# A change to a kernel

A Trainium2 kernel in Tile for eight cores. Each change is traced through the code before it is run; then its result is given, and at the end why.

## The inputs

From the reference program:

~~~python
kernel_name = 'mk_seq_postln_d1_jaxref_r8_a51fd0'
~~~

The reference program's inputs, by name, type and shape, before any split over the cores:

~~~text
L0_attn_x: bfloat16 [4, 1024, 128]
L0_attn_w_aq: bfloat16 [128, 8, 128]
L0_attn_w_ak: bfloat16 [128, 8, 128]
L0_attn_w_av: bfloat16 [128, 8, 128]
L0_attn_w_ao: bfloat16 [8, 128, 128]
L0_ffn_w1_w: bfloat16 [512, 128]
L0_ffn_w1_s: bfloat16 [512]
L0_ffn_w2_w: bfloat16 [512, 128]
L0_ffn_w2_s: bfloat16 [512]
L0_ffn_h1_w: bfloat16 [512, 512]
L0_ffn_h1_s: bfloat16 [512]
L0_ffn_h2_w: bfloat16 [512, 512]
L0_ffn_h2_s: bfloat16 [512]
L0_ffn_w3_w: bfloat16 [128, 512]
L0_ffn_w3_s: bfloat16 [128]
~~~

## The kernel

This version passes the check below.

~~~python
import numpy as np
import ml_dtypes
from contextlib import ExitStack
import concourse.bass as bass
from concourse import mybir
from concourse.libnrt import (
    PhysicalAddress,
    get_dma_mask_from_physical,
    logical_to_physical_core_id,
)
F32 = mybir.dt.float32
BF16 = mybir.dt.bfloat16
ACT = mybir.ActivationFunctionType
ALU = mybir.AluOpType
ENG = mybir.EngineType
NH = 4
T = 1024
EPS = 1e-5
ALL = ("core_a", "core_b", "hbm")
CHUNKS = {"W": (0, 4), "U": (4, 2), "V": (6, 2)}
def input_shard_spec():
    spec = {
        "L0_attn_x": (("core_a", "core_b"), None, None),
        "L0_attn_w_aq": (None, "hbm", None),
        "L0_attn_w_ak": (None, "hbm", None),
        "L0_attn_w_av": (None, "hbm", None),
        "L0_attn_w_ao": ("hbm", None, None),
    }
    for n in ("w1", "w2", "h1", "h2", "w3"):
        spec[f"L0_ffn_{n}_w"] = (ALL, None)
        spec[f"L0_ffn_{n}_s"] = (ALL,)
    return spec
ORDER = """
xp0:P weok:D xe0:A weoq:D rm_q100:P rm_q000:P re_q100:A rm_k001:P re_q000:D rm_k101:P re_k001:A
rm_q001:P rt_q000:D rm_k000:P re_k101:A rm_q101:P rt_k001:D xh:G re_q001:A xp1:P re_q101:A vp:P
rt_q001:D re_k000:A rt_k101:D vpe:A rm_k100:P wsc:D ra_q00:G xe1:A vq:P re_k100:A vqe:D rm_q110:P
rm_q111:P rs_q00:G re_q110:A rm_k110:P rt_k000:D vm5:P re_q111:A vm1:P rt_q110:D ve5:A ra_k00:G vm7:P
rt_q111:D ve1:A rs_k00:D re_k110:A rs_q11:G ra_q11:D ve7:A S_W00:P rt_k100:D S_W02:P rt_q101:D
E_W00:A ra_k10:G rm_k011:P vm0:P rs_k10:D vm3:P ve0:A rt_q100:D rm_q010:P M_W0:G S_W01:P E_W02:A
re_q010:D re_k011:A S_U11:P ve3:D ra_q10:G E_W01:A rm_k010:P rt_k011:D vm6:P vm2:P E_U11:A rt_q010:D
rs_q10:G S_V12:P ve2:D rm_q011:P re_k010:A S_U12:P ve6:D E_V12:A rt_k010:D V_W012:P E_U12:A wp:P
R_W012:D ra_k01:G rt_k110:D S_W10:P re_q011:A N_W012:D S_V11:P we:D E_W10:A rs_k01:G rm_k111:P
V_W010:P rt_q011:D vm4:P re_k111:A M_W1:G V_W000:P E_V11:A ra_q01:D S_W11:P ve4:D V_W002:P wg:G
E_W11:A rs_q01:D S_W12:P R_W002:D R_W010:D N_W010:D E_W12:A S_U02:P N_W002:D rt_k111:D A_W002:G
S_U01:P E_U02:A R_W000:D V_W100:P N_W000:D V_W102:P A_W012:D E_U01:A A_W000:G rs_k11:D S_U00:P
ra_k11:D V_W112:P A_W010:G R_W100:D E_U00:A R_W102:D N_W100:D V_W110:P R_W112:D S_U10:P A_W100:D
N_W102:A M_U0:G N_W112:D S_V02:P E_U10:A A_W102:D V_U000:P R_W110:D A_W112:D E_V02:A M_U1:G N_W110:D
S_V01:P R_U000:D A_W110:D N_U000:D S_V03:P X_W:G E_V01:A A_U000:D V_U010:P E_V03:A S_V00:P R_U010:D
N_U010:D V_U110:P E_V00:A A_U010:D fWin:P R_U110:D M_V0:G S_V13:P N_U110:A fWLb1:D fWLb0:D fWLg1:D
S_V10:P fWLg0:D E_V13:A fWLv:D V_V010:P fWLr:G E_V10:A fWy1:D V_U100:P fWy0:D R_V010:D gtab:A M_V1:G
N_V010:D fWt:P V_V000:P R_U100:D fWyt:D N_U100:D A_U100:G fWa0:P R_V000:D N_V000:D fWa2:P A_U110:G
fWth00:A A_V000:D V_V110:P fWth20:A fWs100:D X_U:G A_V010:G fWs120:D V_V100:P fWs200:D R_V100:D
fUin:P fWs220:D N_V100:A fULb0:D A_V100:G fWh0:P R_V110:D fULg0:D N_V110:A fULv:D fULr:G A_V110:D
fUy0:D X_V:G fUt:P fWg0:A fUyt:D fUa0:P fVin:P fWh1:P fUth00:A fVLb0:D fVLg0:D fUs100:D fVLv:D
fUs200:D fVLr:G fVy0:D fUh0:P fWg1:A fVt:P fWo:P fUg0:A fVyt:D fVa0:P fWz:D fUh1:P fWMb1:D fVth01:A
fWMb0:D fVth00:A fWMg1:D fVs101:D fVs100:D fUg1:A fWMg0:D fVs201:D fWMv:D fVs200:D fUo:P fWMr:G
fVh0:P fUz:D fWfin0:D fVk0:P fWfin1:D fUMb0:D gat0:G fVg00:A fUMg0:D fUMv:D fVg01:A fVh1:P fUMr:G
fVk1:P fUfin0:D fVg10:A fVg11:A fVo:P fVz:D fVMb0:D fVMg0:D fVMv:D fVMr:G fVfin0:D gat1:G
"""
def _tables():
    pos = np.arange(T, dtype=np.float64)
    freq = np.power(10000.0, -np.arange(64, dtype=np.float64) / 64)
    ang = freq[:, None] * pos[None, :]
    cos = np.cos(ang)
    sin = np.sin(ang)
    tab = np.zeros((128, 2, 2, 512), np.float64)
    for half in range(2):
        for row in (0, 64):
            tab[row : row + 64, half, 0] = cos[:, half * 512 : half * 512 + 512]
            tab[row : row + 64, half, 1] = sin[:, half * 512 : half * 512 + 512]
    pair = np.zeros((128, 2, 128))
    for r in range(8):
        for a in range(16):
            pair[r * 16 + a, 0, (r // 2) * 16 + a] = 1
            pair[r * 16 + a, 1, 64 + (r // 2) * 16 + a] = 1
    small = np.concatenate([np.eye(128), pair.reshape(128, 256)], axis=1)
    bf = ml_dtypes.bfloat16
    return np.ascontiguousarray(tab.reshape(128, 2048)).astype(bf), small.astype(bf)
def _score_tiles(q0, nq):
    tiles = []
    cur, width = [], 0
    off = [(J, max(0, J + 1 - q0)) for J in range(q0 + nq - 1)]
    for J, i0 in sorted(off, key=lambda p: p[1]):
        w = (nq - i0) * 128
        for t in tiles:
            if t[1] + w <= 512:
                t[0].append((J, i0, nq - i0, t[1]))
                t[1] += w
                break
        else:
            tiles.append([[(J, i0, nq - i0, 0)], w])
    diag = [(q0 + i, i, 1, i * 128) for i in range(nq)]
    if nq * 128 + tiles[-1][1] <= 512:
        short = tiles.pop()
        tiles.append([diag + [(J, i0, n, c + nq * 128) for J, i0, n, c in short[0]], nq * 128 + short[1]])
    else:
        tiles.append([diag, nq * 128])
    return tiles[-1:] + tiles[:-1]
def kernel(tc, ins, outs):
    nc = tc.nc
    out = outs[0]
    x = ins["L0_attn_x"]
    tab_np, small_np = _tables()
    tab_d = nc.inline_tensor(tab_np, name="rope_tab")
    small_d = nc.inline_tensor(small_np, name="small_tab")
    V, G = nc.vector, nc.gpsimd
    es = ExitStack()
    with es:
        const = es.enter_context(tc.tile_pool(name="const", bufs=1))
        work = es.enter_context(tc.tile_pool(name="work", bufs=2))
        dram = es.enter_context(tc.tile_pool(name="dram", bufs=1, space=bass.MemoryType.DRAM))
        ps_s = es.enter_context(tc.tile_pool(name="ps_s", bufs=2, space=bass.MemoryType.PSUM))
        ps_r = es.enter_context(tc.tile_pool(name="ps_r", bufs=4, space=bass.MemoryType.PSUM))
        rx, snd, fin, gat = {}, {}, {}, {}
        for c, (q0, nq) in CHUNKS.items():
            rx[c] = const.tile([128, nq, 128], BF16, name=f"rx{c}")
            snd[c] = const.tile([128, nq, 128], BF16, name=f"snd{c}")
        for g in range(2):
            fin[g] = const.tile([128, 2, 128], BF16, name=f"fin{g}")
            gat[g] = dram.tile([4, 512, 128], BF16, name=f"gat{g}")
        wmine = const.tile([128, 704], BF16, name="wmine")
        wall = const.tile([128, 8, 704], BF16, name="wall")
        cc = es.enter_context(
            tc.collective(
                replica_groups=[list(range(8))],
                shared_outs=[*(t[:] for t in rx.values()), *(t[:] for t in gat.values()), wall[:]],
                sems=6,
            )
        )
        sem_rx = dict(zip("WUV", cc.sems[0:3]))
        sem_gat = cc.sems[3:5]
        sem_w = cc.sems[5]
        small = const.tile([128, 384], BF16, name="small")
        tab = const.tile([128, 2, 2, 512], BF16, name="tab")
        xn = const.tile([128, 8, 128], BF16, name="xn")
        wq = const.tile([128, 512], BF16, name="wq")
        wk = const.tile([128, 512], BF16, name="wk")
        wv = const.tile([128, 512], BF16, name="wv")
        wo = const.tile([128, 4, 128], BF16, name="wo")
        w12 = const.tile([128, 128], BF16, name="w12")
        h12 = const.tile([128, 512], BF16, name="h12")
        w3n = const.tile([16, 512], BF16, name="w3n")
        s12 = const.tile([128, 1], BF16, name="s12")
        sh12 = const.tile([128, 1], BF16, name="sh12")
        s3 = const.tile([16, 1], BF16, name="s3")
        ident = small[:, 0:128]
        xr = x[0].rearrange("(k p) m -> p k m", p=128)
        col = lambda n: ins[f"L0_ffn_{n}_s"][:].rearrange("(p o) -> p o", o=1)
        nc.sync.dma_start(out=xn[:, 0:4], in_=xr[:, 0:4])
        nc.scalar.dma_start(out=small[:, 0:128], in_=small_d[:, 0:128])
        nc.sync.dma_start(out=wk[:], in_=ins["L0_attn_w_ak"][:].rearrange("m h d -> m (h d)"))
        nc.scalar.dma_start(out=wq[:], in_=ins["L0_attn_w_aq"][:].rearrange("m h d -> m (h d)"))
        nc.sync.dma_start(out=tab[:, 0], in_=tab_d[:, 0:1024])
        nc.sync.dma_start(out=wv[:], in_=ins["L0_attn_w_av"][:].rearrange("m h d -> m (h d)"))
        nc.sync.dma_start(out=wo[:], in_=ins["L0_attn_w_ao"][:].rearrange("h d m -> d h m"))
        nc.sync.dma_start(out=xn[:, 4:8], in_=xr[:, 4:8])
        nc.sync.dma_start(out=tab[:, 1], in_=tab_d[:, 1024:2048])
        nc.sync.dma_start(out=h12[0:64], in_=ins["L0_ffn_h1_w"][:])
        nc.sync.dma_start(out=h12[64:128], in_=ins["L0_ffn_h2_w"][:])
        nc.sync.dma_start(out=w12[0:64], in_=ins["L0_ffn_w1_w"][:])
        nc.sync.dma_start(out=w12[64:128], in_=ins["L0_ffn_w2_w"][:])
        nc.sync.dma_start(out=w3n[:], in_=ins["L0_ffn_w3_w"][:])
        nc.sync.dma_start(out=small[:, 128:384], in_=small_d[:, 128:384])
        warm = const.tile([128, 512], BF16, name="warm")
        V.memset(warm[:], 0.0)
        warm_f = const.tile([128, 1], F32, name="warm_f")
        nc.scalar.activation(out=warm_f[:], in_=warm[:, 0:1], func=ACT.Exp)
        mhalf = const.tile([128, 2, 1], F32, name="mhalf")
        G.memset(mhalf[:], -0.5)
        vp = const.tile([128, 8, 4, 130], BF16, name="vp")
        G.memset(vp[:, :, :, 128:130], 1.0)
        with nc.allow_non_contiguous_dma(reason="small scale vectors"):
            G.dma_start(out=s12[0:64], in_=col("w1"))
            G.dma_start(out=s12[64:128], in_=col("w2"))
            G.dma_start(out=sh12[0:64], in_=col("h1"))
            G.dma_start(out=sh12[64:128], in_=col("h2"))
            G.dma_start(out=s3[:], in_=col("w3"))
        xT = const.tile([128, 1024], BF16, name="xT")
        rot = {
            kind: [const.tile([128, 2, 1024], BF16, name=f"{kind}r{p}") for p in range(2)] for kind in "qk"
        }
        wraw = {"q": wq, "k": wk}
        weo = {kind: const.tile([128, 2, 2, 2, 64], BF16, name=f"weo{kind}") for kind in "kq"}
        wvT = const.tile([128, 512], BF16, name="wvT")
        wvo = const.tile([128, 512], BF16, name="wvo")
        w12s = const.tile([128, 128], BF16, name="w12s")
        h12s = const.tile([128, 512], BF16, name="h12s")
        w3s = const.tile([16, 512], BF16, name="w3s")
        wallv = wall[:].rearrange("p R (j n) -> p n (R j)", j=16)
        acc = {c: const.tile([128, nq, 128], F32, name=f"acc{c}") for c, (q0, nq) in CHUNKS.items()}
        engs = {"D": V, "G": G}
        steps = {}
        def step(name):
            def reg(fn):
                steps[name] = fn
            return reg
        def psum(tag, shape, dt, name):
            return (ps_s if tag == "s" else ps_r).tile(shape, dt, name=name, tag=tag)
        def evac(e, out, in_):
            if e == "A":
                nc.scalar.copy(out=out, in_=in_)
            else:
                engs[e].tensor_copy(out, in_)
        S = {}
        def warmup(n):
            pt = psum("s", [128, 1024], F32, "pwarm")
            for _ in range(n):
                nc.tensor.matmul(pt[:, 0:512], lhsT=warm[:, 0:128], rhs=warm[:], start=True, stop=True)
        xh = const.tile([128, 8, 128], BF16, name="xh")
        @step("xh")
        def _(e):
            if e == "A":
                nc.scalar.activation(out=xh[:], in_=xn[:], func=ACT.Copy, scale=0.5)
            else:
                engs[e].tensor_scalar(out=xh[:], in0=xn[:], scalar1=0.5, scalar2=None, op0=ALU.mult)
        for kind in "kq":
            @step(f"weo{kind}")
            def _(e, kind=kind):
                w5 = wraw[kind][:].rearrange("m (p hh eo d) -> m p eo hh d", p=2, hh=2, eo=2)
                for p in range(2):
                    V.tensor_copy(weo[kind][:, p], w5[:, p])
        for hf in range(2):
            @step(f"xp{hf}")
            def _(e, hf=hf):
                S["xp", hf] = psum("r", [128, 512], BF16, "pt")
                for k in range(4):
                    nc.tensor.transpose(S["xp", hf][:, k * 128 : k * 128 + 128], xn[:, hf * 4 + k, :], ident)
            @step(f"xe{hf}")
            def _(e, hf=hf):
                evac(e, xT[:, hf * 512 : hf * 512 + 512], S["xp", hf][:])
        @step("vp")
        def _(e):
            S["vp"] = psum("r", [128, 512], BF16, "pt")
            for h in range(4):
                nc.tensor.transpose(S["vp"][:, h * 128 : h * 128 + 128], wv[:, h * 128 : h * 128 + 128], ident)
        @step("vpe")
        def _(e):
            evac(e, wvT[:], S["vp"][:])
        @step("vq")
        def _(e):
            S["vq"] = psum("r", [128, 512], F32, "pw")
            for h in range(4):
                sl = slice(h * 128, h * 128 + 128)
                nc.tensor.matmul(S["vq"][:, sl], lhsT=wvT[:, sl], rhs=wo[:, h, :], start=True, stop=True)
        @step("vqe")
        def _(e):
            evac(e, wvo[:], S["vq"][:])
        def rope(kind, p, hf):
            n = f"{kind}{p}{hf}"
            cols = slice(hf * 512, hf * 512 + 512)
            ab = const.tile([128, 2, 512], BF16, name=f"ab{n}")
            L = {}
            for eo in range(2):
                @step(f"rm_{n}{eo}")
                def _(e, eo=eo):
                    L["ps", eo] = psum("r", [128, 512], F32, "pr")
                    nc.tensor.matmul(
                        L["ps", eo][:],
                        lhsT=weo[kind][:, p, eo].rearrange("m a d -> m (a d)"),
                        rhs=xT[:, cols],
                        start=True,
                        stop=True,
                    )
                @step(f"re_{n}{eo}")
                def _(e, eo=eo):
                    evac(e, ab[:, eo, :], L["ps", eo][:])
                @step(f"rt_{n}{eo}")
                def _(e, eo=eo):
                    if "t" not in L:
                        L["t"] = work.tile([128, 2, 2, 512], BF16, name="ropet", bufs=4)
                    V.tensor_tensor(
                        out=L["t"][:, eo],
                        in0=ab[:, eo, :].rearrange("p (o n) -> p o n", o=1).to_broadcast([128, 2, 512]),
                        in1=tab[:, hf],
                        op=ALU.mult,
                    )
            @step(f"rs_{n}")
            def _(e):
                t = L["t"]
                engs[e].tensor_tensor(out=rot[kind][p][:, 0, cols], in0=t[:, 0, 0], in1=t[:, 1, 1], op=ALU.subtract)
            @step(f"ra_{n}")
            def _(e):
                t = L["t"]
                engs[e].tensor_tensor(out=rot[kind][p][:, 1, cols], in0=t[:, 1, 0], in1=t[:, 0, 1], op=ALU.add)
        for kind in "kq":
            for p in range(2):
                for hf in range(2):
                    rope(kind, p, hf)
        for k in range(8):
            @step(f"vm{k}")
            def _(e, k=k):
                S["vm", k] = psum("r", [128, 512], F32, "pvp")
                nc.tensor.matmul(S["vm", k][:], lhsT=xT[:, k * 128 : k * 128 + 128], rhs=wvo[:], start=True, stop=True)
            @step(f"ve{k}")
            def _(e, k=k):
                evac(e, vp[:, k, :, 0:128], S["vm", k][:].rearrange("p (h d) -> p h d", h=4))
        @step("wsc")
        def _(e):
            engs[e].tensor_scalar(out=w12s[:], in0=w12[:], scalar1=s12[:], scalar2=None, op0=ALU.mult)
            for dst, src, sc in ((h12s, h12, sh12), (w3s, w3n, s3)):
                engs[e].tensor_scalar(
                    out=dst[:].rearrange("p (k R j) -> p k R j", k=4, R=8),
                    in0=src[:].rearrange("p (R k j) -> p k R j", k=4, R=8),
                    scalar1=sc[:],
                    scalar2=None,
                    op0=ALU.mult,
                )
        @step("wp")
        def _(e):
            pt = S["wp"] = psum("r", [128, 704], BF16, "ptw")
            nc.tensor.transpose(pt[:, 0:128], w12s[:], ident)
            for k in range(4):
                nc.tensor.transpose(pt[:, 128 + k * 128 : 256 + k * 128], h12s[:, k * 128 : k * 128 + 128], ident)
            for k in range(4):
                nc.tensor.transpose(pt[:, 640 + k * 16 : 656 + k * 16], w3s[:, k * 128 : k * 128 + 128], small[0:16, 0:16])
        @step("we")
        def _(e):
            evac(e, wmine[:].rearrange("p (j n) -> p n j", j=16), S["wp"][:].rearrange("p (n j) -> p n j", j=16))
        @step("wg")
        def _(e):
            inc = cc.remote_dma_broadcast_einops(wall[:], wmine[:], remote_sem=sem_w, repeat="R p n -> S p R n")
            cc.wait_inc(sem_w, inc, acquire=[wall[:]])
        def w_l1(which, c):
            return wallv[:, which * 4 + c, :]
        def w_h(which, k, c):
            return wallv[:, 8 + k * 8 + which * 4 + c, :]
        def w_o(k):
            return wallv[:, 40 + k, :]
        def attn(c, p):
            q0, nq = CHUNKS[c]
            u = f"{c}{p}"
            tiles = _score_tiles(q0, nq)
            P = const.tile([128, len(tiles), 2, 512], BF16, name=f"P{u}")
            qr, kr = rot["q"][p], rot["k"][p]
            where = {}
            for n, (items, width) in enumerate(tiles):
                for J, i0, ni, o in items:
                    for i in range(ni):
                        where[J, i0 + i] = (n, o + i * 128)
                @step(f"S_{u}{n}")
                def _(e, n=n, items=items):
                    ps = S["s", u, n] = psum("s", [128, 2, 512], F32, "ps")
                    for J, i0, ni, o in items:
                        for eo in range(2):
                            for hh in range(2):
                                rows = slice(hh * 64, hh * 64 + 64)
                                qc = (q0 + i0) * 128
                                nc.tensor.matmul(
                                    ps[:, hh, o : o + ni * 128],
                                    lhsT=kr[rows, eo, J * 128 : J * 128 + 128],
                                    rhs=qr[rows, eo, qc : qc + ni * 128],
                                    start=(eo == 0),
                                    stop=(eo == 1),
                                )
                @step(f"E_{u}{n}")
                def _(e, n=n, width=width):
                    nc.scalar.activation(
                        out=P[:, n, :, 0:width], in_=S["s", u, n][:, :, 0:width], func=ACT.Exp, scale=1.0 / 128
                    )
            @step(f"M_{u}")
            def _(e):
                dg = P[:, 0, :, 0 : nq * 128].rearrange("p h (b i) -> p h b i", i=128)
                G.affine_select(
                    out=dg,
                    in_=dg,
                    pattern=[[0, 2], [0, nq], [1, 128]],
                    compare_op=ALU.is_ge,
                    fill=0.0,
                    base=0,
                    channel_multiplier=-1,
                )
            for hh in range(2):
                for i0 in range(0, nq, 2):
                    pvsteps(c, p, hh, i0, P, where)
        def pvsteps(c, p, hh, i0, P, where):
            q0, nq = CHUNKS[c]
            h = 2 * p + hh
            nm = f"{c}{p}{hh}{i0}"
            L = {}
            ac = acc[c][:, i0 : i0 + 2, :]
            @step(f"V_{nm}")
            def _(e):
                pv = L["pv"] = psum("r", [128, 2, 256], F32, "pv")
                for s in range(2):
                    last = q0 + i0 + s
                    for J in range(last + 1):
                        n, o = where[J, i0 + s]
                        nc.tensor.matmul(
                            pv[:, s, 0:129],
                            lhsT=P[:, n, hh, o : o + 128],
                            rhs=vp[:, J, h, 0:129],
                            start=(J == 0),
                            stop=(J == last),
                        )
            @step(f"R_{nm}")
            def _(e):
                L["rinv"] = work.tile([128, 2, 1], F32, name="rinv", bufs=6)
                V.reciprocal(L["rinv"][:], L["pv"][:, :, 128:129])
            @step(f"N_{nm}")
            def _(e):
                pv, rinv = L["pv"], L["rinv"]
                tmp = L["tmp"] = work.tile([128, 2, 128], F32, name="tmp", bufs=8)
                if e == "A":
                    for s in range(2):
                        nc.scalar.activation(
                            out=tmp[:, s, :], in_=pv[:, s, 0:128], func=ACT.Copy, scale=rinv[:, s, :]
                        )
                else:
                    V.tensor_tensor(
                        out=tmp[:], in0=pv[:, :, 0:128], in1=rinv[:].to_broadcast([128, 2, 128]), op=ALU.mult
                    )
            @step(f"A_{nm}")
            def _(e):
                dst = snd[c][:, i0 : i0 + 2, :] if h == 3 else ac
                prev = xh[:, q0 + i0 : q0 + i0 + 2, :] if h == 0 else ac
                engs[e].tensor_tensor(out=dst, in0=prev, in1=L["tmp"][:], op=ALU.add)
        for c in CHUNKS:
            for p in range(2):
                attn(c, p)
            @step(f"X_{c}")
            def _(e, c=c):
                inc = cc.remote_dma_broadcast_einops(
                    rx[c][:], snd[c][:], remote_sem=sem_rx[c], rearrange="R (S a) k m -> S (R a) k m"
                )
                cc.wait_inc(sem_rx[c], inc, acquire=[rx[c][:]])
        @step("gtab")
        def _(e):
            nc.scalar.activation(out=warm_f[:], in_=warm[:, 0:1], func=ACT.Gelu)
        def layernorm(pre, post, src, dst, nt):
            L = {}
            for t in range(nt):
                @step(f"{pre}b{t}")
                def _(e, t=t):
                    st = L["st", t] = work.tile([128, 6], F32, name="st", bufs=4)
                    V.bn_stats(out=st[:], in_=src()[:, t, :])
                @step(f"{pre}g{t}")
                def _(e, t=t):
                    if "mv" not in L:
                        L["mv"] = work.tile([128, 2, 2], F32, name="mv", bufs=6)
                    V.bn_aggr(out=L["mv"][:, t, :], in_=L["st", t][:])
                @step(f"{post}{t}")
                def _(e, t=t):
                    V.tensor_scalar(
                        out=dst()[:, t, :],
                        in0=src()[:, t, :],
                        scalar1=L["mv"][:, t, 0:1],
                        scalar2=L["rs"][:, t, :],
                        op0=ALU.subtract,
                        op1=ALU.mult,
                    )
            @step(f"{pre}v")
            def _(e):
                ve = L["ve"] = work.tile([128, 2, 1], F32, name="ve", bufs=6)
                V.tensor_scalar(out=ve[:, 0:nt], in0=L["mv"][:, 0:nt, 1:2], scalar1=EPS, scalar2=None, op0=ALU.add)
            @step(f"{pre}r")
            def _(e):
                r = L["rs"] = work.tile([128, 2, 1], F32, name="rstd", bufs=6)
                G.tensor_tensor(out=r[:, 0:nt], in0=L["ve"][:, 0:nt], in1=mhalf[:, 0:nt], op=ALU.pow)
        def ffn(c):
            q0, nq = CHUNKS[c]
            nt = nq // 2
            N = nt * 128
            kk = 4 // nt
            parts = 2 if c == "V" else 1
            f = f"f{c}"
            y = const.tile([128, nt, 128], BF16, name=f"y{c}")
            yT = const.tile([128, N], BF16, name=f"yT{c}")
            hs = [const.tile([128, 4, N], BF16, name=f"h{n}{c}") for n in range(3)]
            z = const.tile([128, nt, 128], F32, name=f"z{c}")
            out_t = fin[0][:] if c == "W" else fin[1][:, "UV".index(c) : "UV".index(c) + 1, :]
            L = {}
            @step(f"{f}in")
            def _(e):
                L["p1"] = psum("r", [128, nt, 128], F32, "p1")
                rv = rx[c][:].rearrange("p (t o) m -> p t o m", o=2)
                for o in range(2):
                    nc.tensor.matmul(
                        L["p1"][:], lhsT=small[:, 128 + o * 128 : 256 + o * 128], rhs=rv[:, :, o, :], start=(o == 0), stop=(o == 1)
                    )
            layernorm(f"{f}L", f"{f}y", lambda: L["p1"], lambda: y, nt)
            @step(f"{f}t")
            def _(e):
                L["pt"] = psum("r", [128, N], BF16, "pt")
                for t in range(nt):
                    nc.tensor.transpose(L["pt"][:, t * 128 : t * 128 + 128], y[:, t, :], ident)
            @step(f"{f}yt")
            def _(e):
                evac(e, yT[:], L["pt"][:])
            for k0 in range(0, 4, kk):
                @step(f"{f}a{k0}")
                def _(e, k0=k0):
                    ab = L["ab", k0] = psum("s", [128, 2, kk, N], F32, "pab")
                    w = kk // parts
                    for h in range(parts):
                        for which in range(2):
                            for k in range(h * w, h * w + w):
                                nc.tensor.matmul(ab[:, which, k, :], lhsT=w_l1(which, k0 + k), rhs=yT[:], start=True, stop=True)
                for h in range(parts):
                    w = kk // parts
                    ks = slice(h * w, h * w + w)
                    @step(f"{f}th{k0}{h}")
                    def _(e, k0=k0, h=h, ks=ks, w=w):
                        th = L["th", k0, h] = work.tile([128, w, N], F32, name=f"th{w}")
                        nc.scalar.activation(out=th[:], in_=L["ab", k0][:, 0, ks], func=ACT.Tanh, scale=0.5)
                    @step(f"{f}s1{k0}{h}")
                    def _(e, k0=k0, h=h, ks=ks):
                        th = L["th", k0, h]
                        V.scalar_tensor_tensor(
                            out=th[:], in0=th[:], scalar=1.0, in1=L["ab", k0][:, 0, ks], op0=ALU.add, op1=ALU.mult
                        )
                    @step(f"{f}s2{k0}{h}")
                    def _(e, k0=k0, h=h, ks=ks, w=w):
                        o = k0 + h * w
                        V.scalar_tensor_tensor(
                            out=hs[0][:, o : o + w, :],
                            in0=L["th", k0, h][:],
                            scalar=0.5,
                            in1=L["ab", k0][:, 1, ks],
                            op0=ALU.mult,
                            op1=ALU.mult,
                        )
            def hidden(w, ks, first, last):
                ph = L["ph", w]
                for o in range(4):
                    for k in ks:
                        nc.tensor.matmul(
                            ph[:, o, :], lhsT=w_h(w, k, o), rhs=hs[w][:, k, :], start=first(o, k), stop=last(o, k)
                        )
            for w in range(2):
                @step(f"{f}h{w}")
                def _(e, w=w):
                    L["ph", w] = psum("s", [128, 4, N], F32, "ph")
                    if parts == 1:
                        hidden(w, range(4), lambda o, k: k == 0, lambda o, k: k == 3)
                    else:
                        hidden(w, range(2), lambda o, k: o + k == 0, lambda o, k: False)
                if parts == 1:
                    @step(f"{f}g{w}")
                    def _(e, w=w):
                        nc.scalar.activation(out=hs[w + 1][:], in_=L["ph", w][:], func=ACT.Gelu)
                else:
                    @step(f"{f}k{w}")
                    def _(e, w=w):
                        hidden(w, range(2, 4), lambda o, k: False, lambda o, k: o + k == 6)
                    for h in range(2):
                        @step(f"{f}g{w}{h}")
                        def _(e, w=w, h=h):
                            sl = slice(2 * h, 2 * h + 2)
                            nc.scalar.activation(out=hs[w + 1][:, sl], in_=L["ph", w][:, sl], func=ACT.Gelu)
            @step(f"{f}o")
            def _(e):
                L["po"] = psum("r", [128, nt, 128], F32, "po")
                for t in range(nt):
                    for k in range(4):
                        nc.tensor.matmul(
                            L["po"][:, t, :], lhsT=hs[2][:, k, t * 128 : t * 128 + 128], rhs=w_o(k), start=(k == 0), stop=(k == 3)
                        )
            @step(f"{f}z")
            def _(e):
                V.tensor_tensor(out=z[:], in0=L["po"][:], in1=y[:], op=ALU.add)
            layernorm(f"{f}M", f"{f}fin", lambda: z, lambda: out_t, nt)
        for c in CHUNKS:
            ffn(c)
        def gather(g):
            sem = sem_gat[g]
            for arm in tc.SwitchCoreId([ENG.Pool, ENG.SP]):
                r = arm.logical % 8
                dst_phys = logical_to_physical_core_id(arm.logical - r, arm.node_id_4, trn_type="TRN2")
                pa = PhysicalAddress.from_phys(dst_phys, node_id=arm.node_id_4)
                mask = get_dma_mask_from_physical(arm.pa.phys, dst_phys)
                dv = gat[g][:].rearrange("b (t o c a) m -> c o b a t m", t=2, o=2, c=8, a=16)[r]
                cc.remote_dma(
                    dv, fin[g][:], remote_sem=sem, pid=pa.pnc, routing_id=pa.rid, dma_engine_mask=mask
                )
                if r == 0:
                    total = 0
                    for rr in range(8):
                        sp = logical_to_physical_core_id(arm.logical + rr, arm.node_id_4, trn_type="TRN2")
                        total += bin(get_dma_mask_from_physical(sp, dst_phys)).count("1")
                    cc.wait_inc(sem, total, acquire=[gat[g][:]])
                    ov = out[:, g * 512 : g * 512 + 512, :].rearrange("b (s r) m -> s b (r m)", s=16)
                    iv = gat[g][:].rearrange("b (s r) m -> s b (r m)", s=16)
                    nc.sync.dma_start(out=ov, in_=iv)
        steps["gat0"] = lambda e: gather(0)
        steps["gat1"] = lambda e: gather(1)
        warmup(6)
        with tc.manual_schedule(engines={ENG.PE, ENG.Activation, ENG.DVE, ENG.Pool}):
            for item in ORDER.split():
                name, e = item.rsplit(":", 1)
                steps[name](e)
~~~

## The check

Each version is built for the chip and then run in the instruction-level simulator with its race detector on. The run must end, and the outputs must be finite and agree with the reference within bounds. A version can fail by a data race, a semaphore race, a deadlock, NaN or inf, wrong values, a read of memory that it has not written, or a refusal by the build. The simulator fills memory that was never written with NaN and refuses most reads of bytes that still belong to an earlier tile. Tile gives a tile its slot at its first write; tiles of one tag take their slots in the order in which the code first writes them, while other ready work may be reordered; a deadlock over slots is found when the kernel is built.

## Change 1, to the kernel above

~~~diff
--- before.py
+++ after.py
@@ -16,6 +16,7 @@
 NH = 4
 T = 1024
 EPS = 1e-5
+RMIN, RMAX = 1e-30, 1e26
 ALL = ("core_a", "core_b", "hbm")
 CHUNKS = {"W": (0, 4), "U": (4, 2), "V": (6, 2)}
 def input_shard_spec():
@@ -33,29 +34,31 @@
 ORDER = """
 xp0:P weok:D xe0:A weoq:D rm_q100:P rm_q000:P re_q100:A rm_k001:P re_q000:D rm_k101:P re_k001:A
 rm_q001:P rt_q000:D rm_k000:P re_k101:A rm_q101:P rt_k001:D xh:G re_q001:A xp1:P re_q101:A vp:P
-rt_q001:D re_k000:A rt_k101:D vpe:A rm_k100:P wsc:D ra_q00:G xe1:A vq:P re_k100:A vqe:D rm_q110:P
-rm_q111:P rs_q00:G re_q110:A rm_k110:P rt_k000:D vm5:P re_q111:A vm1:P rt_q110:D ve5:A ra_k00:G vm7:P
-rt_q111:D ve1:A rs_k00:D re_k110:A rs_q11:G ra_q11:D ve7:A S_W00:P rt_k100:D S_W02:P rt_q101:D
-E_W00:A ra_k10:G rm_k011:P vm0:P rs_k10:D vm3:P ve0:A rt_q100:D rm_q010:P M_W0:G S_W01:P E_W02:A
-re_q010:D re_k011:A S_U11:P ve3:D ra_q10:G E_W01:A rm_k010:P rt_k011:D vm6:P vm2:P E_U11:A rt_q010:D
-rs_q10:G S_V12:P ve2:D rm_q011:P re_k010:A S_U12:P ve6:D E_V12:A rt_k010:D V_W012:P E_U12:A wp:P
-R_W012:D ra_k01:G rt_k110:D S_W10:P re_q011:A N_W012:D S_V11:P we:D E_W10:A rs_k01:G rm_k111:P
-V_W010:P rt_q011:D vm4:P re_k111:A M_W1:G V_W000:P E_V11:A ra_q01:D S_W11:P ve4:D V_W002:P wg:G
-E_W11:A rs_q01:D S_W12:P R_W002:D R_W010:D N_W010:D E_W12:A S_U02:P N_W002:D rt_k111:D A_W002:G
-S_U01:P E_U02:A R_W000:D V_W100:P N_W000:D V_W102:P A_W012:D E_U01:A A_W000:G rs_k11:D S_U00:P
-ra_k11:D V_W112:P A_W010:G R_W100:D E_U00:A R_W102:D N_W100:D V_W110:P R_W112:D S_U10:P A_W100:D
-N_W102:A M_U0:G N_W112:D S_V02:P E_U10:A A_W102:D V_U000:P R_W110:D A_W112:D E_V02:A M_U1:G N_W110:D
-S_V01:P R_U000:D A_W110:D N_U000:D S_V03:P X_W:G E_V01:A A_U000:D V_U010:P E_V03:A S_V00:P R_U010:D
-N_U010:D V_U110:P E_V00:A A_U010:D fWin:P R_U110:D M_V0:G S_V13:P N_U110:A fWLb1:D fWLb0:D fWLg1:D
-S_V10:P fWLg0:D E_V13:A fWLv:D V_V010:P fWLr:G E_V10:A fWy1:D V_U100:P fWy0:D R_V010:D gtab:A M_V1:G
-N_V010:D fWt:P V_V000:P R_U100:D fWyt:D N_U100:D A_U100:G fWa0:P R_V000:D N_V000:D fWa2:P A_U110:G
-fWth00:A A_V000:D V_V110:P fWth20:A fWs100:D X_U:G A_V010:G fWs120:D V_V100:P fWs200:D R_V100:D
-fUin:P fWs220:D N_V100:A fULb0:D A_V100:G fWh0:P R_V110:D fULg0:D N_V110:A fULv:D fULr:G A_V110:D
-fUy0:D X_V:G fUt:P fWg0:A fUyt:D fUa0:P fVin:P fWh1:P fUth00:A fVLb0:D fVLg0:D fUs100:D fVLv:D
-fUs200:D fVLr:G fVy0:D fUh0:P fWg1:A fVt:P fWo:P fUg0:A fVyt:D fVa0:P fWz:D fUh1:P fWMb1:D fVth01:A
-fWMb0:D fVth00:A fWMg1:D fVs101:D fVs100:D fUg1:A fWMg0:D fVs201:D fWMv:D fVs200:D fUo:P fWMr:G
-fVh0:P fUz:D fWfin0:D fVk0:P fWfin1:D fUMb0:D gat0:G fVg00:A fUMg0:D fUMv:D fVg01:A fVh1:P fUMr:G
-fVk1:P fUfin0:D fVg10:A fVg11:A fVo:P fVz:D fVMb0:D fVMg0:D fVMv:D fVMr:G fVfin0:D gat1:G
+rt_q001:D re_k000:A rt_k101:D vpe:A rm_k100:P wsc:D ra_q00:G xe1:A vq:P re_k100:A vqe:D
+rm_q110:P rm_q111:P rs_q00:G re_q110:A rm_k110:P rt_k000:D vm5:P re_q111:A vm1:P rt_q110:D ve5:A
+ra_k00:G vm7:P rt_q111:D ve1:A rs_k00:D re_k110:A rs_q11:G ra_q11:D ve7:A S_W00:P rt_k100:D
+S_W02:P rt_q101:D E_W00:A ra_k10:G rm_k011:P vm0:P rs_k10:D vm3:P ve0:A rt_q100:D rm_q010:P
+M_W0:G S_W01:P E_W02:A re_q010:D re_k011:A S_U11:P ve3:D ra_q10:G E_W01:A rm_k010:P rt_k011:D
+vm6:P vm2:P E_U11:A rt_q010:D rs_q10:G S_V12:P ve2:D rm_q011:P re_k010:A S_U12:P ve6:D E_V12:A
+rt_k010:D V_W012:P E_U12:A wp:P R_W012:D ra_k01:G rt_k110:D S_W10:P re_q011:A N_W012:D S_V11:P
+we:D E_W10:A rs_k01:G rm_k111:P V_W010:P rt_q011:D vm4:P re_k111:A M_W1:G V_W000:P E_V11:A
+ra_q01:D S_W11:P ve4:D V_W002:P wg:G E_W11:A rs_q01:D S_W12:P R_W002:D R_W010:D N_W010:D E_W12:A
+S_U02:P N_W002:D rt_k111:D A_W002:G S_U01:P E_U02:A R_W000:D V_W100:P N_W000:D V_W102:P A_W012:D
+E_U01:A A_W000:G rs_k11:D S_U00:P ra_k11:D V_W112:P A_W010:G R_W100:D E_U00:A R_W102:D N_W100:D
+V_W110:P R_W112:D S_U10:P A_W100:D N_W102:A M_U0:G N_W112:D S_V02:P E_U10:A A_W102:D V_U000:P
+R_W110:D A_W112:D E_V02:A M_U1:G N_W110:D S_V01:P R_U000:D A_W110:D N_U000:D S_V03:P X_W:G
+E_V01:A A_U000:D V_U010:P E_V03:A S_V00:P R_U010:D N_U010:D V_U110:P E_V00:A A_U010:D fWin:P
+R_U110:D M_V0:G S_V13:P N_U110:A fWLb1:D fWLb0:D fWLg1:D S_V10:P fWLg0:D E_V13:A fWLv:D V_V010:P
+fWLr:G E_V10:A fWy1:D V_U100:P fWy0:D R_V010:D gtab:A M_V1:G N_V010:D fWt:P V_V000:P R_U100:D
+fWyt:D N_U100:D A_U100:G fWa0:P R_V000:D N_V000:D fWa2:P A_U110:G fWth00:A A_V000:D V_V110:P
+fWth20:A fWs100:D X_U:G A_V010:G fWs120:D V_V100:P fWs200:D R_V100:D fUin:P fWs220:D N_V100:A
+fULb0:D A_V100:G fWh0:P R_V110:D fULg0:D N_V110:A gd0:D gd1:D gdp:P gde:D fULv:D fULr:G A_V110:D
+fUy0:D X_V:G gdx:G fUt:P fWg0:A fUyt:D fUa0:P fVin:P fWh1:P fUth00:A fVLb0:D fVLg0:D fUs100:D
+fVLv:D fUs200:D fVLr:G fVy0:D fUh0:P fWg1:A fVt:P fWo:P fUg0:A fVyt:D fVa0:P fWz:D fUh1:P
+fWMb1:D fVth01:A fWMb0:D fVth00:A fWMg1:D fVs101:D fVs100:D fUg1:A fWMg0:D fVs201:D fWMv:D
+fVs200:D fUo:P fWMr:G fVh0:P fUz:D gds:D fWfin0:D fVk0:P fWfin1:D fUMb0:D gat0:G fVg00:A fUMg0:D
+fUMv:D fVg01:A fVh1:P fUMr:G fVk1:P fUfin0:D fVg10:A fVg11:A fVo:P fVz:D fVMb0:D fVMg0:D fVMv:D
+fVMr:G fVfin0:D gat1:G
 """
 def _tables():
     pos = np.arange(T, dtype=np.float64)
@@ -111,25 +114,29 @@
         dram = es.enter_context(tc.tile_pool(name="dram", bufs=1, space=bass.MemoryType.DRAM))
         ps_s = es.enter_context(tc.tile_pool(name="ps_s", bufs=2, space=bass.MemoryType.PSUM))
         ps_r = es.enter_context(tc.tile_pool(name="ps_r", bufs=4, space=bass.MemoryType.PSUM))
-        rx, snd, fin, gat = {}, {}, {}, {}
+        rx, snd, fin, gat, rx2, gat2 = {}, {}, {}, {}, {}, {}
         for c, (q0, nq) in CHUNKS.items():
             rx[c] = const.tile([128, nq, 128], BF16, name=f"rx{c}")
+            rx2[c] = const.tile([128, nq, 128], BF16, name=f"rx2{c}")
             snd[c] = const.tile([128, nq, 128], BF16, name=f"snd{c}")
         for g in range(2):
             fin[g] = const.tile([128, 2, 128], BF16, name=f"fin{g}")
             gat[g] = dram.tile([4, 512, 128], BF16, name=f"gat{g}")
+            gat2[g] = dram.tile([4, 512, 128], BF16, name=f"gat2{g}")
         wmine = const.tile([128, 704], BF16, name="wmine")
         wall = const.tile([128, 8, 704], BF16, name="wall")
+        fmine = const.tile([1, 2], BF16, name="fmine")
+        fall = const.tile([1, 8, 2], BF16, name="fall")
         cc = es.enter_context(
             tc.collective(
                 replica_groups=[list(range(8))],
-                shared_outs=[*(t[:] for t in rx.values()), *(t[:] for t in gat.values()), wall[:]],
-                sems=6,
+                shared_outs=[t[:] for t in (*rx.values(), *gat.values(), *rx2.values(), *gat2.values(), wall, fall)],
+                sems=12,
             )
         )
         sem_rx = dict(zip("WUV", cc.sems[0:3]))
-        sem_gat = cc.sems[3:5]
-        sem_w = cc.sems[5]
+        sem_gat = list(cc.sems[3:5])
+        sem_w, sem_f = cc.sems[5:7]
         small = const.tile([128, 384], BF16, name="small")
         tab = const.tile([128, 2, 2, 512], BF16, name="tab")
         xn = const.tile([128, 8, 128], BF16, name="xn")
@@ -165,6 +172,9 @@
         V.memset(warm[:], 0.0)
         warm_f = const.tile([128, 1], F32, name="warm_f")
         nc.scalar.activation(out=warm_f[:], in_=warm[:, 0:1], func=ACT.Exp)
+        one_b = const.tile([128, 1], BF16, name="one_b")
+        G.memset(one_b[:], 1.0)
+        G.memset(fmine[:], 0.0)
         mhalf = const.tile([128, 2, 1], F32, name="mhalf")
         G.memset(mhalf[:], -0.5)
         vp = const.tile([128, 8, 4, 130], BF16, name="vp")
@@ -326,6 +336,7 @@
             return wallv[:, 8 + k * 8 + which * 4 + c, :]
         def w_o(k):
             return wallv[:, 40 + k, :]
+        rinvs = const.tile([128, NH, 8, 1], F32, name="rinvs")
         def attn(c, p):
             q0, nq = CHUNKS[c]
             u = f"{c}{p}"
@@ -394,8 +405,9 @@
                         )
             @step(f"R_{nm}")
             def _(e):
-                L["rinv"] = work.tile([128, 2, 1], F32, name="rinv", bufs=6)
-                V.reciprocal(L["rinv"][:], L["pv"][:, :, 128:129])
+                b = q0 + i0
+                L["rinv"] = rinvs[:, h, b : b + 2, :]
+                V.reciprocal(L["rinv"], L["pv"][:, :, 128:129])
             @step(f"N_{nm}")
             def _(e):
                 pv, rinv = L["pv"], L["rinv"]
@@ -407,7 +419,7 @@
                         )
                 else:
                     V.tensor_tensor(
-                        out=tmp[:], in0=pv[:, :, 0:128], in1=rinv[:].to_broadcast([128, 2, 128]), op=ALU.mult
+                        out=tmp[:], in0=pv[:, :, 0:128], in1=rinv.to_broadcast([128, 2, 128]), op=ALU.mult
                     )
             @step(f"A_{nm}")
             def _(e):
@@ -423,11 +435,38 @@
                     rx[c][:], snd[c][:], remote_sem=sem_rx[c], rearrange="R (S a) k m -> S (R a) k m"
                 )
                 cc.wait_inc(sem_rx[c], inc, acquire=[rx[c][:]])
+        @step("gd0")
+        def _(e):
+            r2 = rinvs[:].rearrange("p h b o -> p (h b o)")
+            cl = S["cl"] = const.tile([128, NH * 8], F32, name="cl")
+            V.tensor_scalar(out=cl[:], in0=r2, scalar1=RMIN, scalar2=RMAX, op0=ALU.max, op1=ALU.min)
+        @step("gd1")
+        def _(e):
+            r2 = rinvs[:].rearrange("p h b o -> p (h b o)")
+            S["ne"] = const.tile([128, NH * 8], BF16, name="ne")
+            V.tensor_tensor(out=S["ne"][:], in0=S["cl"][:], in1=r2, op=ALU.not_equal)
+        @step("gdp")
+        def _(e):
+            S["gdp"] = psum("r", [128, 512], F32, "pg")
+            nc.tensor.matmul(S["gdp"][0:1, 0 : NH * 8], lhsT=one_b[:], rhs=S["ne"][:], start=True, stop=True)
+        @step("gde")
+        def _(e):
+            V.tensor_reduce(
+                out=fmine[:, 0:1], in_=S["gdp"][0:1, 0 : NH * 8], axis=mybir.AxisListType.X, op=ALU.max
+            )
+        @step("gdx")
+        def _(e):
+            inc = cc.remote_dma_broadcast_einops(fall[:], fmine[:], remote_sem=sem_f, repeat="R p f -> S p R f")
+            cc.wait_inc(sem_f, inc, acquire=[fall[:]])
+        @step("gds")
+        def _(e):
+            bad = S["bad"] = const.tile([1, 1], mybir.dt.int32, name="bad")
+            V.tensor_reduce(out=bad[:], in_=fall[:, :, 0], axis=mybir.AxisListType.X, op=ALU.max)
         @step("gtab")
         def _(e):
             nc.scalar.activation(out=warm_f[:], in_=warm[:, 0:1], func=ACT.Gelu)
         def layernorm(pre, post, src, dst, nt):
-            L = {}
+            L = {"new": True}
             for t in range(nt):
                 @step(f"{pre}b{t}")
                 def _(e, t=t):
@@ -435,7 +474,7 @@
                     V.bn_stats(out=st[:], in_=src()[:, t, :])
                 @step(f"{pre}g{t}")
                 def _(e, t=t):
-                    if "mv" not in L:
+                    if L.pop("new", False):
                         L["mv"] = work.tile([128, 2, 2], F32, name="mv", bufs=6)
                     V.bn_aggr(out=L["mv"][:, t, :], in_=L["st", t][:])
                 @step(f"{post}{t}")
@@ -451,6 +490,7 @@
             @step(f"{pre}v")
             def _(e):
                 ve = L["ve"] = work.tile([128, 2, 1], F32, name="ve", bufs=6)
+                L["new"] = True
                 V.tensor_scalar(out=ve[:, 0:nt], in0=L["mv"][:, 0:nt, 1:2], scalar1=EPS, scalar2=None, op0=ALU.add)
             @step(f"{pre}r")
             def _(e):
@@ -583,8 +623,89 @@
                     nc.sync.dma_start(out=ov, in_=iv)
         steps["gat0"] = lambda e: gather(0)
         steps["gat1"] = lambda e: gather(1)
+        def redo():
+            for g in range(2):
+                gat[g] = gat2[g]
+            for c in CHUNKS:
+                rx[c] = rx2[c]
+            sem_rx.update(zip("WUV", cc.sems[7:10]))
+            sem_gat[:] = cc.sems[10:12]
+            for c, (q0, nq) in CHUNKS.items():
+                for i in range(nq):
+                    b = q0 + i
+                    w = (b + 1) * 128
+                    for h in range(NH):
+                        p, hh = divmod(h, 2)
+                        rows = slice(hh * 64, hh * 64 + 64)
+                        ps = psum("s", [128, 1024], F32, "psf")
+                        for k0 in range(0, w, 512):
+                            k1 = min(w, k0 + 512)
+                            for eo in range(2):
+                                nc.tensor.matmul(
+                                    ps[:, k0:k1],
+                                    lhsT=rot["q"][p][rows, eo, b * 128 : w],
+                                    rhs=rot["k"][p][rows, eo, k0:k1],
+                                    start=(eo == 0),
+                                    stop=(eo == 1),
+                                )
+                        sc = work.tile([128, 1024], F32, name="sc")
+                        V.tensor_copy(sc[:, 0:w], ps[:, 0:w])
+                        G.affine_select(
+                            out=sc[:, b * 128 : w],
+                            in_=sc[:, b * 128 : w],
+                            pattern=[[-1, 128]],
+                            compare_op=ALU.is_ge,
+                            fill=-1e30,
+                            base=0,
+                            channel_multiplier=1,
+                        )
+                        top = work.tile([128, 2], F32, name="top")
+                        V.tensor_reduce(out=top[:, 0:1], in_=sc[:, 0:w], axis=mybir.AxisListType.X, op=ALU.max)
+                        V.tensor_scalar(out=top[:, 1:2], in0=top[:, 0:1], scalar1=-1.0 / 128, scalar2=None, op0=ALU.mult)
+                        pr = work.tile([128, 1024], BF16, name="pr")
+                        nc.scalar.activation(
+                            out=pr[:, 0:w], in_=sc[:, 0:w], func=ACT.Exp, scale=1.0 / 128, bias=top[:, 1:2]
+                        )
+                        prT = work.tile([128, 1024], BF16, name="prT")
+                        for k0 in range(0, w, 512):
+                            k1 = min(w, k0 + 512)
+                            pt = psum("r", [128, 512], BF16, "ptf")
+                            for k in range(k0, k1, 128):
+                                nc.tensor.transpose(pt[:, k - k0 : k - k0 + 128], pr[:, k : k + 128], ident)
+                            V.tensor_copy(prT[:, k0:k1], pt[:, 0 : k1 - k0])
+                        pv = psum("r", [128, 512], F32, "pvf")
+                        for J in range(b + 1):
+                            nc.tensor.matmul(
+                                pv[:, 0:129],
+                                lhsT=prT[:, J * 128 : J * 128 + 128],
+                                rhs=vp[:, J, h, 0:129],
+                                start=(J == 0),
+                                stop=(J == b),
+                            )
+                        rinv = work.tile([128, 1], F32, name="rinv")
+                        V.reciprocal(rinv[:], pv[:, 128:129])
+                        V.scalar_tensor_tensor(
+                            out=snd[c][:, i, :] if h == 3 else acc[c][:, i, :],
+                            in0=pv[:, 0:128],
+                            scalar=rinv[:],
+                            in1=xh[:, b, :] if h == 0 else acc[c][:, i, :],
+                            op0=ALU.mult,
+                            op1=ALU.add,
+                        )
+            order = [item.rsplit(":", 1) for item in ORDER.split()]
+            for c in CHUNKS:
+                steps[f"X_{c}"]("G")
+            for c in CHUNKS:
+                for name, e in order:
+                    if name.startswith(f"f{c}"):
+                        steps[name](e)
+            for g in range(2):
+                gather(g)
         warmup(6)
         with tc.manual_schedule(engines={ENG.PE, ENG.Activation, ENG.DVE, ENG.Pool}):
             for item in ORDER.split():
                 name, e = item.rsplit(":", 1)
                 steps[name](e)
+            flag = nc.values_load(S["bad"][0:1, 0:1], min_val=0, max_val=128)
+        with tc.If(flag > 0):
+            redo()
~~~

### Trace

1. The hunks, in order.
 - `RMIN, RMAX = 1e-30, 1e26` are added.
 - ORDER is rewrapped and gains `gd0 gd1 gdp gde gdx gds`.
 - `rx2` and `gat2` are added, with `fmine` [1,2] and `fall` [1,8,2], and `sems` goes from 6 to 12.
 - `one_b` and a memset of `fmine` are added.
 - `rinvs` [128,4,8,1] replaces the rotating `rinv` in R and N.
 - The six guard steps are defined.
 - `layernorm` gets a "new" token for `mv`.
 - `redo()`, a `values_load` and `tc.If(flag > 0)` are added.

2. Semaphores. `cc.sems[0:3]` serve rx, 3:5 serve gat, 5 is `sem_w` and 6 is `sem_f`. In `redo`, 7:10 serve rx2 and 10:12 serve gat2. That makes 12, equal to `sems=12`, and no index is used twice. Could a second-pass increment meet a first-pass wait? No: `sem_rx.update(...)` and `sem_gat[:] = ...` run only when `redo` is traced, after every first-pass step. `sem_gat` is now a list, so the slice assignment works.

3. `rinvs` coverage. R writes `rinvs[:, h, b : b + 2, :]` with `b = q0 + i0`. W gives b=0 and b=2 for h=0..3, eight writes. U gives b=4 for four heads, and V gives b=6 for four heads. Sixteen writes of two columns fill all 32 columns. Is any R after `gd0`? The last are `R_V100:D` and `R_V110:D`, and `gd0:D` follows `N_V110:A`, so no NaN column is read.
 N takes `rinv[:, s, :]` as [128,1] on ACT and `rinv.to_broadcast([128, 2, 128])` on DVE. `rinv` is now an access pattern, so the dropped `[:]` matches. Each R writes its own columns, so no slot rotation is needed.

4. `gd0` and `gd1`. `cl` is F32 [128,32]. The clamp uses two immediates, and 1e-30 is a normal fp32 value. `gd1` compares `cl` with `r2`, both SBUF tensors starting at partition 0, so the different-quadrant hazard that the Trainium skill's VectorE page describes is not formed. `gd1` reads what `gd0` wrote on the same engine; tile dependencies cover that edge. `ne` is exactly 0 or 1 in bf16.

5. `gdp`. lhsT is [128,1] and rhs [128,32], so the output is [1,32] at `[0:1, 0:32]`, with start and stop in one matmul. `one_b` is filled by `G.memset`. `gde` reads only those 32 written columns, one PSUM input, and writes SBUF. A max over counts of at most 128 is exact in bf16, so no accumulation loses precision.

6. Slots of tag "r", four bufs. The first writes around the addition run `V_V000, V_V110, V_V100, fUin, gdp, fUt, fVin, fVt, fWo`. `gdp` takes the slot of `V_V000`, whose reader `N_V000:D` is earlier. `fUt` takes that of `V_V100`, read by `N_V100:A`, also earlier. `fVin` can take that of `V_V110` (`N_V110:A` earlier). `fVt` can take that of `gdp`, last read by `gde:D`. `fWo` takes that of `fUin`, read by `fUy0:D`.
 Can PE and DVE wait on each other? PE at `gdp` needs `gd1`, which needs `R_V110` and hence `V_V110`, earlier on PE. DVE at `gde` needs `gdp`, ahead of which PE has `fWh0`. That needs `fWs220:D`, earlier on DVE. No cycle closes.

7. The flag exchange. `fmine` is fully set by the memset, then column 0 by `gde`, before `gdx:G`. The pattern "R p f -> S p R f" turns [1,2] into [1,8,2], the shape of `fall`, so all eight entries arrive. `gds` reads `fall[:, :, 0]` after `acquire=[fall[:]]`. Pool has sent X_V before `gdx` on every core, and each core sends its flag before it waits, so no cross-core cycle forms. Whether the helper accepts a one-partition source is decided in lines not printed.

8. `gds` writes a [1,1] int32 in SBUF through DVE. Zeros convert exactly. `values_load` reads it at the end of the manual block, bounds 0 to 128, and the largest count is 128.

9. The flag value. The denominators are sums of `exp(score/128)` multiplied by the ones column. The kernel passes without a maximum subtraction, so they are finite and positive. For bfloat16 inputs of ordinary scale the reciprocals lie far inside 1e-30 to 1e26. `ne` is zero everywhere, the flag is 0 on all cores, and `redo` should not execute, though it must build.

10. `layernorm` token. For fWL the order is g1, g0, v. g1 pops True and allocates, g0 gets False and reuses, and `v` sets "new" again. fWy1 and fWy0 then read the same `mv`. Each pre-stage has its own L, so first-pass behaviour is unchanged; a second pass gets new tiles.

11. Building `redo`. `psf` is [128,1024] F32, two banks, the existing size of tag "s". `ptf` and `pvf` fit one bank. For b=0, w=128 and one piece is computed; for b=4, w=640 with pieces 0:512 and 512:640 in separate banks; for b=7, w=1024 with two full banks. Each piece accumulates eo=0 then eo=1 on one row group. `affine_select` acts on `sc` in SBUF, since Pool cannot touch PSUM. `scalar_tensor_tensor` has one PSUM tensor input. `rot`, `vp` and `xh` are not overwritten later.
 The replay walks fW, fU, fV in ORDER. Every "s" tile has its readers before the second tile after it: `fWa0, fWa2, fWh0` with `fWs120` and `fWs200` before `fWh0` in list order. `rx[c]`, `gat[g]` and both semaphore maps are looked up at call time, so the second names are used.
 Would rewriting `snd` and `fin` race with first-pass sends? The lines tying local send completion to a write are not printed, and the branch is not taken.

12. Space. Large const tiles: about 147,200 bytes per partition with rx2. Work: ropet 16,384, tmp 8,192, th2 and th4 8,192, giving about 180,000. `redo` adds sc 8,192, pr 4,096 and prT 4,096. The total is about 196,400 plus some 1 to 2 KiB of small tiles, against about 212,992 usable. It fits. PSUM stays at 4 + 4 banks.

13. Control flow. All cores receive the same eight flags, so a taken branch would be uniform. The second semaphores are neither incremented nor waited on when it is not taken. How the builder treats `SwitchCoreId` and `wait_inc` inside `If` is not printed.

14. Weighing. No printed line shows a fault. The riskiest new access is the read of `fall` in `gds`, closed by `cc.wait_inc(sem_f, inc, acquire=[fall[:]])`. The remaining exposure is a build refusal of the one-partition broadcast or of collectives inside the conditional. The forecast is a pass.

Verdict before the run: it passes the check (chance of passing: 77 in 100).

### Result

The version passed the check.

## Why change 1 passed

A near version read memory that it had not written, or went out of bounds:

~~~text
concourse.bass_interp.WorkerFailure: Worker process crashed during simulation: 1 (exit code 1), 2 (exit code 1), 3 (exit code 1), 4 (exit code 1), 5 (exit code 1), 8 (exit code 1)
Worker 1 raised RuntimeError: Attempt to read data for sbuf tensor mv_756 (id: 110) accessed memory that's partially uninitialized
(The other workers' errors are in this exception's `raised`, and on stderr.)
~~~

From that version to this one:

~~~diff
--- before.py
+++ after.py
@@ -467,5 +467,5 @@
             nc.scalar.activation(out=warm_f[:], in_=warm[:, 0:1], func=ACT.Gelu)
         def layernorm(pre, post, src, dst, nt):
-            L = {}
+            L = {"new": True}
             for t in range(nt):
                 @step(f"{pre}b{t}")
@@ -475,5 +475,5 @@
                 @step(f"{pre}g{t}")
                 def _(e, t=t):
-                    if L.pop("new", True):
+                    if L.pop("new", False):
                         L["mv"] = work.tile([128, 2, 2], F32, name="mv", bufs=6)
                     V.bn_aggr(out=L["mv"][:, t, :], in_=L["st", t][:])
~~~

The easiest place to break was the sharing of `mv` in `layernorm`. For W, `nt` is 2 and ORDER runs `fWLg1`, `fWLg0`, then `fWLv`, which reads `L["mv"][:, 0:nt, 1:2]`. Both aggregation steps must therefore write the same tile. `L = {"new": True}` gives the first one a token, and `L.pop("new", False)` makes the second reuse the tile. `fWLv` puts the token back, so a replay gets a fresh tile.

The near version had `L.pop("new", True)` on an empty dictionary. A missing key also returned True, so `fWLg1` filled column 1 of one tile and `fWLg0` filled column 0 of another. `L["mv"]` then named the second tile, and its column 1 was unwritten. That matches "accessed memory that's partially uninitialized" on `mv_756`. The message does not name the reading instruction; `fWLv` is the likely one. The rule comes from the check: a version can fail by a read of memory that it has not written. The earlier kernel was protected by `if "mv" not in L`.

The flag path also holds. `cc.wait_inc(sem_f, inc, acquire=[fall[:]])` makes the later read in `gds` wait for the count. All 32 columns of `rinvs` are written before `gd0`.

On a chip. No chip run of this version is shown, and a pass in the simulator leaves that open.

The trace in hindsight. The forecast was right, and step 10 decided it: "g1 pops True and allocates, g0 gets False and reuses" is exactly what the near version lacked. Step 14 ranked the read of `fall` as riskiest, though the demonstrated break was in `mv`.

Step 13 is false in "neither incremented nor waited on when it is not taken": the join pads the other path up to the largest announced total, and every announced count is waited for at the kernel's end.

Steps 7, 11 and 13 left doubts on unprinted lines: the one-partition broadcast, the reuse of `snd` and `fin`, and collectives inside `If`. The pass settles that all of it builds, and that the broadcast runs. With the flag at 0, the execution of `redo` is not run.

To carry over. When a replayable step list replaces an "already allocated" test with a one-shot token, walk the first pass with two sub-tiles in issue order, and check that all their writers and the joint reader get the same tile.
